# A change to a kernel

A Trainium2 kernel in raw Bass. Each change is traced through the code before it is run; then its result is given, and at the end why.

## The inputs

From the reference program:

~~~python
kernel_name = 'mk_sandwich_d1_jaxref_r8_a41854'
_drawn_inputs = setup_inputs
def setup_inputs(seed: int=0):
    np.random.seed(seed)
    _w = jnp.asarray
    def _L0_attn_setup():
        import jax, jax.numpy as jnp
        import numpy as np
        from jax import lax
        D_MODEL = 128
        STATE_DIM = 64
        BATCH = 4
        SEQ_LEN = 1024
        def _cayley_eigenvalues(a_params, n):
            half = n // 2
            a_full = jnp.zeros((n,), dtype=a_params.dtype)
            a_full = a_full.at[1:half + 1].set(a_params)
            a_full = a_full.at[half + 1:].set(-a_params[::-1][:n - half - 1])
            a_hat = jnp.fft.fft(a_full)
            omega = jnp.imag(a_hat)
            ones = jnp.ones_like(omega)
            num = lax.complex(ones, -omega)
            den = lax.complex(ones, omega)
            return num / den
        key = jax.random.key(seed)
        k1, k2, k3, k4 = jax.random.split(key, 4)
        u = jax.random.normal(k1, (BATCH, SEQ_LEN, D_MODEL), dtype=jnp.float32)
        a_params = jax.random.normal(k2, (STATE_DIM // 2,), dtype=jnp.float32) * 0.1
        B_w = jax.random.normal(k3, (STATE_DIM, D_MODEL), dtype=jnp.float32) / np.sqrt(D_MODEL)
        C_w = jax.random.normal(k4, (D_MODEL, STATE_DIM), dtype=jnp.float32) / np.sqrt(STATE_DIM)
        D = jnp.ones((D_MODEL,), dtype=jnp.float32)
        return {'u': u, 'a_params': a_params, 'B_w': B_w, 'C_w': C_w, 'D': D}
    _L0_attn_in = _L0_attn_setup()
    def _L0_ffn_setup():
        import jax, jax.numpy as jnp
        import numpy as np
        B, S, H = (2, 128, 128)
        E, F = (8, 512)
        GATE_TEMP = 0.1
        key = jax.random.key(seed)
        ks = jax.random.split(key, 6)
        s_h = 1.0 / np.sqrt(H)
        s_f = 1.0 / np.sqrt(F)
        return {'hidden_states': jax.random.normal(ks[0], (B, S, H), dtype=jnp.float32), 'w_router': jax.random.normal(ks[1], (H, E), dtype=jnp.float32) * s_h, 'w_gating': jax.random.normal(ks[2], (H, E), dtype=jnp.float32) * s_h, 'w_gate': jax.random.normal(ks[3], (E, H, F), dtype=jnp.float32) * s_h, 'w_up': jax.random.normal(ks[4], (E, H, F), dtype=jnp.float32) * s_h, 'w_down': jax.random.normal(ks[5], (E, F, H), dtype=jnp.float32) * s_f}
    _L0_ffn_in = _L0_ffn_setup()
    _d = {'L0_attn_u': _L0_attn_in['u'], 'L0_attn_a_params': _L0_attn_in['a_params'], 'L0_attn_B_w': _L0_attn_in['B_w'], 'L0_attn_C_w': _L0_attn_in['C_w'], 'L0_attn_D': _L0_attn_in['D'], 'L0_ffn_w_router': _L0_ffn_in['w_router'], 'L0_ffn_w_gating': _L0_ffn_in['w_gating'], 'L0_ffn_w_gate': _L0_ffn_in['w_gate'], 'L0_ffn_w_up': _L0_ffn_in['w_up'], 'L0_ffn_w_down': _L0_ffn_in['w_down']}
    _x0 = _d['L0_attn_u']
    _d['L0_attn_u'] = jax.random.normal(jax.random.fold_in(jax.random.key(seed), 1), (16, 512, 128), dtype=_x0.dtype)
    del _x0
    return _d
def setup_inputs(seed=0):
    import zlib
    import numpy as np
    out = dict(_drawn_inputs(seed))
    spreads = {'L0_attn_D': (1.0, 0.2)}
    factors = {}
    for name, (base, spread) in spreads.items():
        noise = np.random.default_rng([zlib.crc32(name.encode()), seed]).standard_normal(out[name].shape)
        drawn = base * np.exp(spread * noise) if base else spread * noise
        out[name] = jnp.asarray(drawn.astype(out[name].dtype))
    for name, factor in factors.items():
        out[name] = (out[name] * factor).astype(out[name].dtype)
    return out
~~~

## The kernel

This version passes the check below. Parts that the changes do not touch are left out, as marked.

~~~python
from contextlib import ExitStack
import numpy as np
import concourse.bass as bass
from concourse import mybir
P = 128
NCHUNK, SEQ, D = 16, 512, 128
NT = SEQ // P
NS = 64
E, F = 8, 512
NB = F // P
UNITS = E * NB
WCOLS = 3 * F
LAG = 4
RING = 5
GATE_SHARP = 10.0
PIECES = WCOLS // F
PE_PIECES = 9
STEP = 16
X_AT = {"load_x": 0, "stats_x": 4, "norm_x": 6, "scale_x_a": 9, "scale_x_b": 10, "block_x": 11, "hi_x": 16, "du": 17,
        "lo_x": 17, "bu": 19, "move_b": 19, "merge": 19, "enter_cos": 20, "enter_sin": 21, "scan": 22, "leave": 23,
        "move_sines": 24, "fold": 24, "hi_w": 25, "lo_w": 26, "c": 28, "y": 30, "block_y": 31}
Y_AT = {"stats_y": 6, "norm_y": 8, "z_a": 11, "z_b": 12, "residual": 12, "stats_x1": 14, "norm_x1": 15, "scale_x1_a": 18,
        "scale_x1_b": 19, "block_xe": 20, "hi_xe": 25, "lo_xe": 26, "logits": 28, "softmax": 29, "peak": 30, "silus": 31}
FIRST_X_AT = {"scale_x_a": 1, "scale_x_b": 2, "turn_x": 3, "hi_x": 4, "du": 4, "lo_x": 5, "bu": 7, "move_b": 7, "merge": 8, "enter_cos": 9, "enter_sin": 9, "scan": 10,
              "leave": 11, "move_sines": 12, "fold": 12, "hi_w": 13, "lo_w": 13, "c": 15, "y": 16}
FIRST_Y_AT = {"turn_y": 17, "stats_y": 17, "var_y": 18, "rstd_y": 18, "own_residual": 20, "stats_x1": 21, "var_x1": 22,
              "rstd_x1": 22, "shift_x1": 23, "scale_x1_a": 24, "scale_x1_b": 25, "turn_xe": 26, "hi_xe": 27, "lo_xe": 28,
              "logits": 29, "softmax": 30, "peak": 31}
SECOND_X_AT = {"stats_x": 5, "norm_x": 6, "scale_x_a": 11, "scale_x_b": 12, "block_x": 13, "hi_x": 18, "du": 19, "lo_x": 19,
               "bu": 22, "move_b": 22, "merge": 22, "enter_cos": 23, "enter_sin": 24, "scan": 25, "leave": 26, "move_sines": 27, "fold": 27, "hi_w": 28, "lo_w": 29, "c": 31}
LATE_Y_AT = {"y": 0, "block_y": 1}
OWN_AT = {"exps": 0, "products": 2, "weights": 3}
FIRST_OWN_AT = {"softmax": 1, "peak": 2, "silus": 3, "exps": 4, "products": 6, "weights": 7, "weigh": 11}
FIRST_HALF, SECOND_HALF = slice(0, SEQ // 2), slice(SEQ // 2, SEQ)
SECOND_OWN_AT = {"silus": 0, "exps": 1, "products": 2, "weights": 3}
FIN_AT = {"fin_turn": 7, "fin_stats": 13, "fin_norm": 18, "fin_a": 21, "fin_b": 22, "fin_add": 23}
def stages(b):
    if b == 0:
        return [(1, FIRST_X_AT), (1, FIRST_Y_AT), (2, SECOND_X_AT)]
    if b == 1:
        return [(2, LATE_Y_AT), (2, Y_AT), (3, X_AT)]
    return [(c, at) for c, at in ((b + 1, Y_AT), (b + 2, X_AT)) if c < NCHUNK]
LN_EPS = 1e-5
MIX_EPS = 1e-9
HALF = SEQ // 2
WARM = 5
LATE_SPLITS = (3, 4, 5, 8, 9, 11, 13, 14, 15, 17, 19, 21, 23, 26, 27)
SMALL = 32
PROJ = P + D + 2 * E
STORED = 16 * (D // SMALL)
X1S = 3
POOL_LO = (1, 3)
def on_pool(k):
    return k % 4 in POOL_LO
N_POOL_LO = sum(on_pool(k) for k in range(UNITS))
N_DVE_LO = UNITS - N_POOL_LO
def slot(c, k):
    return (UNITS * c + k) % RING
def lo_count(k):
    return sum(on_pool(j) == on_pool(k) for j in range(k + 1))
def build(nc, x_in, proj_in, angles_in, d_in, wgate_in, wup_in, wdown_in, out):
    f32, f32r = mybir.dt.float32, mybir.dt.float32r
    ALU, ACT, AX = mybir.AluOpType, mybir.ActivationFunctionType, mybir.AxisListType
    x_tok = x_in.rearrange("b (j p) d -> b p j d", p=P)
    out_tok = out.rearrange("b (j p) d -> b p j d", p=P)
    wdown_v = wdown_in.rearrange("e (b p) h -> e p b h", p=P)
    out_dram = nc.dram_tensor("out_scratch", [SEQ, D], f32, kind="Internal").ap()
    cw_dram = nc.dram_tensor("cw_scratch", [2, E, SEQ], f32, kind="Internal").ap()
    xn_dram = nc.dram_tensor("xn_scratch", [D, SEQ], f32, kind="Internal").ap()
    y_dram = nc.dram_tensor("y_scratch", [SEQ, D], f32, kind="Internal").ap()
    xe_dram = nc.dram_tensor("xe_scratch", [D, SEQ], f32, kind="Internal").ap()
    with ExitStack() as ctx:
        def sb(name, shape, dt=f32):
            return ctx.enter_context(nc.sbuf_tensor(name, shape, dt))
        def ps(name):
            return ctx.enter_context(nc.psum_tensor(name, [P, SEQ], f32))
        def sem(name):
            return ctx.enter_context(nc.semaphore(name))
        ident = sb("ident", [P, P])
        half = sb("half", [P, 2 * NT])
        pair_mean = sb("pair_mean", [P, 2 * NT, 2])
        stats13 = sb("stats13", [P, 2 * NT, 6])
        mv2 = sb("mv2", [P, NT, 2])
        minus = sb("minus", [P, P], f32r)
        angles = sb("angles", [NS // 2, P + 1])
        d_col = sb("d_col", [P, 1])
        w_hi, w_lo = sb("w_hi", [P, E, WCOLS], f32r), sb("w_lo", [P, E, WCOLS], f32r)
        stage = sb("stage", [P, 2, WCOLS])
        xe_hi, xe_lo = sb("xe_hi", [P, 2, SEQ], f32r), sb("xe_lo", [P, 2, SEQ], f32r)
        gate = sb("gate", [P, 2, SEQ])
        hid = sb("hid", [P, RING, SEQ])
        hid_hi, hid_lo = sb("hid_hi", [P, RING, SEQ], f32r), sb("hid_lo", [P, RING, SEQ], f32r)
        cw_b = sb("cw_b", [P, 4, SEQ])
        y_part = sb("y_part", [P, 2, SEQ])
        acc = sb("acc", [P, 2, SEQ])
        act_hi, act_lo = sb("act_hi", [P, SEQ], f32r), sb("act_lo", [P, SEQ], f32r)
        x_sb, xn = sb("x_sb", [P, 2, NT, D]), sb("xn", [P, NT, D])
        y_sb = sb("y_sb", [P, SEQ])
        v_sb, sum_sb = sb("v_sb", [P, SEQ]), sb("sum_sb", [P, SEQ])
# ... lines 100 to 136 left out
        cw_stored, cw_spread = sem("cw_stored"), [sem(f"cw_spread{i}") for i in range(4)]
# ... lines 138 to 141 left out
        parts_ready, sines_moved = sem("parts_ready"), sem("sines_moved")
# ... lines 143 to 145 left out
        bu_ready, w_ready, mixed_ready, y_ready = sem("bu_ready"), sem("w_ready"), sem("mixed_ready"), sem("y_ready")
# ... lines 147 to 149 left out
        logits_ready, raw_read, lg_ready, silus_ready = sem("logits_ready"), sem("raw_read"), sem("lg_ready"), sem("silus_ready")
        cw_ready, cw_t_ready, gate_scaled = sem("cw_ready"), sem("cw_t_ready"), sem("gate_scaled")
        x_stat, x_link, x_rstd, x1n_ready = sem("x_stat"), sem("x_link"), sem("x_rstd"), sem("x1n_ready")
        x_blocked, x_stored, xt_loaded = sem("x_blocked"), sem("x_stored"), sem("xt_loaded")
# ... lines 154 to 170 left out
        def lo_home(n):
            return (g_ps[0], u_ps[0], y_ps[0])[n % 3]
        diag = y_sb[:, 0:D]
        y_home = (n_ps, u_ps[1], m_ps, g_ps[1])
        SOFT_LINKS, ADDS = 8, E - 1
        LAST_LO_POOL, LAST_LO_DVE = UNITS - 2, UNITS - 1
        def for_chunks(body):
            for c in range(NCHUNK):
                body(c, c % 2, c == 0, c == NCHUNK - 1)
        block = ctx.enter_context(nc.Block())
        @block.sync
        def _(sp):
            def load_x(c):
                if c >= 2:
                    sp.wait_ge(x1_ready, c - 1)
                sp.dma_start(x_sb[:, c % 2], x_tok[c]).then_inc(x_loaded[c % 2], 16)
# ... lines 187 to 192 left out
            def load_expert(e):
                s = e % 2
                wait_staged(e, 0)
                sp.dma_start(stage[:, s, 0:F], wgate_in[e]).then_inc(w_loaded[s][0], 16)
                wait_staged(e, 1)
                sp.dma_start(stage[:, s, F:2 * F], wup_in[e]).then_inc(w_loaded[s][1], 16)
                wait_staged(e, 2)
                sp.dma_start(stage[:, s, 2 * F:].rearrange("p (b h) -> p b h", b=NB),
                             wdown_v[e]).then_inc(w_loaded[s][2], 16)
            def store_cw(c, par):
                sp.wait_ge(cw_t_ready, c + 1)
                sp.dma_start(cw_dram[par], cw_t[0:E, :]).then_inc(cw_stored, 16)
            def spread_cw(c, par, e, first):
# ... lines 206 to 211 left out
            def to_tokens(dram, src, done):
                blocks = dram.rearrange("(b c) (a r) -> a c b r", c=SMALL, r=SMALL)
                for a in range(D // SMALL):
                    sp.dma_start(blocks[a], src[a * SMALL:(a + 1) * SMALL, :].rearrange("c (b r) -> c b r", r=SMALL)
                                 ).then_inc(done, 16)
            def to_features(dram, src, done):
                blocks = dram.rearrange("(a r) (j b c) -> b r j a c", r=SMALL, j=NT, c=SMALL)
                for b in range(P // SMALL):
                    sp.dma_start(blocks[b], src[b * SMALL:(b + 1) * SMALL, :].rearrange("r (j a c) -> r j a c", j=NT, c=SMALL)
                                 ).then_inc(done, 16)
            def store_fin(c):
                sp.wait_ge(fin_turned, c + 1)
                if c > 0:
                    sp.wait_ge(fin_loaded, 16 * c)
                to_tokens(out_dram, acc_t, fin_stored)
            def load_fin(c):
                sp.wait_ge(fin_stored, STORED * (c + 1))
                if c > 0:
                    sp.wait_ge(fin_z, c)
                sp.dma_start(ffn[:], out_dram.rearrange("(j p) d -> p j d", p=P)).then_inc(fin_loaded, 16)
            def store_x_blocks(c):
                sp.wait_ge(x_blocked, c - 1)
                if c > 2:
                    sp.wait_ge(xt_loaded, 16 * (c - 2))
                to_features(xn_dram, mix_t, x_stored)
            def load_x_feat(c):
                sp.wait_ge(x_stored, STORED * (c - 1))
                if c > 2:
                    sp.wait_ge(act_lo_ready, 2 * c - 3)
                    sp.wait_ge(du_ready, c - 1)
                if c > 3:
                    sp.wait_ge(xe_lo_ready, c - 1)
                sp.dma_start(feat[:], xn_dram).then_inc(xt_loaded, 16)
            def store_y_blocks(c):
                sp.wait_ge(y_blocked, c - 1)
                if c > 2:
                    sp.wait_ge(y_loaded, 16 * (c - 2))
                to_tokens(y_dram, mix_t, y_stored)
            def load_y_tok(c):
                sp.wait_ge(y_stored, STORED * (c - 1))
                if c > 2:
                    sp.wait_ge(z_ready, c - 2)
                sp.dma_start(y_tok[:], y_dram.rearrange("(j p) d -> p j d", p=P)).then_inc(y_loaded, 16)
            def store_xe_blocks(c):
                sp.wait_ge(xe_blocked, c - 1)
                if c > 2:
                    sp.wait_ge(xet_loaded, 16 * (c - 2))
                to_features(xe_dram, acc_t, xe_stored)
            def load_xe_feat(c):
                sp.wait_ge(xe_stored, STORED * (c - 1))
                if c + 1 < NCHUNK:
                    sp.wait_ge(act_lo_ready, 2 * c + 1)
                    sp.wait_ge(du_ready, c + 1)
                sp.dma_start(feat[:], xe_dram).then_inc(xet_loaded, 16)
            def store_out(c):
                sp.wait_ge(fin_ready, c + 1)
                sp.dma_start(out_tok[c], o_sb[:]).then_inc(out_free, 16)
            sp.dma_start(angles[:], angles_in).then_inc(angle_loaded, 16)
            load_x(0)
            sp.dma_start(proj, proj_in).then_inc(small_loaded, 16)
            sp.dma_start(d_col[:], d_in).then_inc(small_loaded, 16)
            for e in range(2):
                load_expert(e)
            load_x(1)
            for e in range(2, 5):
                load_expert(e)
            def body(c, par, first, last):
                if c != 1 and c + 2 < NCHUNK:
                    load_x(c + 2)
                store_cw(c, par)
                for e in range(E):
                    spread_cw(c, par, e, first)
                    if e == 3 and not first:
                        store_fin(c - 1)
                        load_fin(c - 1)
                    if e == 3 and first:
                        load_expert(5)
                    if e == 4 and first:
                        load_expert(6)
                    if e == 4 and c + 2 < NCHUNK:
                        store_x_blocks(c + 2)
                        load_x_feat(c + 2)
                    if e == 5 and first:
                        load_expert(7)
                    if e == 7 and not first and not last:
                        store_xe_blocks(c + 1)
                        load_xe_feat(c + 1)
                if not first:
                    store_out(c - 1)
                if first:
                    load_x(3)
                if c + 2 < NCHUNK:
                    store_y_blocks(c + 2)
                    load_y_tok(c + 2)
            for_chunks(body)
            sp.wait_ge(end_pair, 1)
            sp.dma_start(out_tok[NCHUNK - 1][:, 0:NT // 2], o_sb[:, 0:NT // 2]).then_inc(out_free, 16)
            sp.wait_ge(fin_ready, NCHUNK)
            sp.dma_start(out_tok[NCHUNK - 1][:, NT // 2:], o_sb[:, NT // 2:]).then_inc(out_free, 16)
            sp.wait_ge(out_free, 16 * (NCHUNK + 2))
            sp.wait_ge(cw_stored, 16 * NCHUNK)
        @block.tensor
        def _(pe):
            def exact(dst, w_h, w_l, x_h, x_l, start=True, stop=True):
                nc.tensor.matmul(dst, w_h, x_h, start=start, stop=False)
                nc.tensor.matmul(dst, w_h, x_l, start=False, stop=False)
                return nc.tensor.matmul(dst, w_l, x_h, start=False, stop=stop)
            def turn(dst, src):
                for j in range(NT):
                    last = nc.tensor.transpose(dst[:, j * P:(j + 1) * P], src(j), ident[:])
                return last
            def make_lo(n):
                e, cols = n // PIECES, slice(n % PIECES * F, (n % PIECES + 1) * F)
                dst = lo_home(n)
                pe.wait_ge(w_hi_done, n + 1)
                if n >= 3:
                    pe.wait_ge(w_lo_act, n - 2)
                nc.tensor.matmul(dst[:], ident[:], stage[:, e % 2, cols], start=True, stop=False)
                nc.tensor.matmul(dst[:], minus[:], w_hi[:, e, cols], start=False, stop=True).then_inc(lo_made, 1)
            def early_turn_x(tiles):
                pe.wait_ge((x_pair, xn_ready)[tiles[0] // 2], 1)
                for j in tiles:
                    last = nc.tensor.transpose(n_ps[:, j * P:(j + 1) * P], xn[:, j, :], ident[:])
                return last
            def early_bu(cols):
                pe.wait_ge(x_copied, 1 if cols == FIRST_HALF else 2)
                return nc.tensor.matmul(m_ps[:, cols], proj[:, 0:P], hid[:, 0, cols], start=True, stop=True)
            def early_skip(tiles):
                for j in tiles:
                    nc.tensor.matmul(y_home[j][:, 0:P], hid[:, 0, j * P:(j + 1) * P], diag, start=True, stop=False)
            def early_c(tiles):
                for j in tiles:
                    last = nc.tensor.matmul(y_home[j][:, 0:P], v_sb[:, j * P:(j + 1) * P], proj[:, P:P + D],
                                            start=False, stop=True)
                    if j == 2:
                        last.then_inc(mixed_ready, 1)
                return last
            def early_turn_xe(dst, tiles):
                for i, j in enumerate(tiles):
                    last = nc.tensor.transpose(dst[:, i * P:(i + 1) * P], xn[:, j, :], ident[:])
                return last
            def keep_warm(n):
                for i in range(n):
                    last = nc.tensor.matmul(y_ps[1][:, 0:2 * P].rearrange("p (a b) -> p a b", a=2), ident[:],
                                            ident[:].unsqueeze(1).broadcast_to([P, 2, P]), start=True, stop=True)
                return last
            def mix_bu(c):
                pe.wait_ge(y_ready, c)
                if c == 1:
                    pe.wait_ge(xe_hi_ready, 1)
# ... lines 362 to 372 left out
            def first_turn_x():
                pe.wait_ge(xn_ready, 2)
                pe.wait_ge(raw_read, 1)
                turn(n_ps, lambda j: xn[:, j, :]).then_inc(xn_turned, 1)
            def first_turn_y():
                pe.wait_ge(y_ready, 2)
                turn(n_ps, lambda j: y_sb[:, j * P:(j + 1) * P]).then_inc(y_turned, 1)
            def first_turn_xe():
                pe.wait_ge(x1n_ready, 1)
                turn(n_ps, lambda j: xn[:, j, :]).then_inc(xe_turned, 1)
# ... lines 383 to 511 left out
            def body(c, par, first, last):
                for k in range(UNITS):
# ... lines 514 to 528 left out
                    for m, at in stages(c):
                        if k == at.get("bu"):
                            mix_bu(m)
                        if k == at.get("c"):
# ... lines 533 to 537 left out
                        if k == at.get("turn_xe"):
                            first_turn_xe()
                        if k == at.get("logits"):
                            mix_logits(m)
            for_chunks(body)
# ... lines 543 to 548 left out
        def _(act):
            def round_piece(e, i):
                act.wait_ge(w_loaded[e % 2][i], 16 * (e // 2 + 1))
                cols = slice(i * F, (i + 1) * F)
                nc.scalar.activation(w_hi[:, e, cols], stage[:, e % 2, cols], ACT.Copy).then_inc(w_hi_done, 1)
            def keep_lo(n):
                e, cols = n // PIECES, slice(n % PIECES * F, (n % PIECES + 1) * F)
                act.wait_ge(lo_made, n + 1)
                nc.scalar.activation(w_lo[:, e, cols], lo_home(n)[:], ACT.Copy).then_inc(w_lo_act, 1)
            def early_norm_x(tiles):
                for j in tiles:
                    last = nc.scalar.activation(xn[:, j, :], x_sb[:, 0, j, :], ACT.Identity, bias=shift[:, j:j + 1],
                                                scale=rstd[:, j:j + 1])
                last.then_inc((x_pair, xn_ready)[tiles[0] // 2], 1)
            def early_copy_x(cols):
                nc.scalar.activation(hid[:, 0, cols], n_ps[:, cols], ACT.Copy).then_inc(x_copied, 1)
            def early_diag():
                nc.scalar.activation(diag, ident[:], ACT.Copy, scale=d_col[:]).then_inc(diag_ready, 1)
            def early_hi_xe(h):
                act.wait_ge((xe_half_turned, xe_turned)[h], 1)
                nc.scalar.activation(xe_hi[:, 0, (FIRST_HALF, SECOND_HALF)[h]], (n_ps, m_ps)[h][:, 0:HALF],
                                     ACT.Copy).then_inc((xe_half_hi, xe_hi_ready)[h], 1)
# ... lines 571 to 599 left out
            def mix_move_b(c):
                act.wait_ge(bu_ready, c + 1)
                nc.scalar.activation(b_small, m_ps[NS:P, :], ACT.Copy).then_inc(b_moved, 1)
            def mix_move_sines(c):
                act.wait_ge(parts_ready, c)
                nc.scalar.activation(w_sin, m_ps[NS:P, :], ACT.Copy).then_inc(sines_moved, 1)
            def mix_hi_w(c):
                act.wait_ge(w_ready, c + 1)
                nc.scalar.activation(act_hi[0:NS, :], v_sb[0:NS, :], ACT.Copy).then_inc(act_hi_ready, 1)
            def mix_z(c, tiles):
                if tiles[0] == 0:
                    act.wait_ge(shift_ready, c)
                    if c >= X1S:
                        act.wait_ge(fin_ready, c - X1S + 1)
                for j in tiles:
                    last = nc.scalar.activation(x1[:, c % X1S, j, :], y_tok[:, j, :], ACT.Identity,
                                                bias=shift[:, j:j + 1], scale=rstd[:, j:j + 1])
                if tiles[-1] == NT - 1:
                    last.then_inc(z_ready, 1)
# ... lines 619 to 628 left out
            def mix_hi_xe(c):
# ... lines 630 to 634 left out
                nc.scalar.activation(xe_hi[:, c % 2, :], src[:], ACT.Copy).then_inc(xe_hi_ready, 1)
            def mix_silus(c):
                act.wait_ge(lg_ready, c + 1)
                nc.scalar.activation(e_neg[:], lg[:], ACT.Silu, bias=-1.0)
                nc.scalar.activation(e_pos[:], lg[:], ACT.Silu, bias=1.0, scale=-1.0).then_inc(silus_ready, 1)
# ... lines 640 to 648 left out
            def silu(c, k, first):
                act.wait_ge(g_done, UNITS * c + k + 1)
                if not (first and k < 2):
                    act.wait_ge(hid_ready, UNITS * c + k - 1)
                nc.scalar.activation(gate[:, k % 2, :], g_ps[k % 2][:], ACT.Silu).then_inc(gate_ready, 1)
            def hid_high(c, k, first):
                act.wait_ge(hid_ready, UNITS * c + k + 1)
                if not (first and k < RING):
                    act.wait_ge(down_done, UNITS * c + k + 1 - RING)
                nc.scalar.activation(hid_hi[:, slot(c, k), :], hid[:, slot(c, k), :], ACT.Copy).then_inc(hi_ready, 1)
            act.wait_ge(const_ready, 4)
            nc.scalar.activation(ang[:, 6:7], ident[:, 0:1], ACT.Silu)
            nc.scalar.activation(minus[:], ident[:], ACT.Copy, scale=-1.0).then_inc(minus_ready, 1)
            act.wait_ge(small_loaded, 32)
            nc.scalar.activation(proj[:, P + D + E:], proj[:, P + D + E:], ACT.Copy, scale=GATE_SHARP).then_inc(gate_scaled, 1)
            nc.scalar.activation(proj_hi[:, 0:NS], proj[:, 0:NS], ACT.Copy)
            nc.scalar.activation(proj_hi[:, P:], proj[:, P:P + D], ACT.Copy)
            nc.scalar.activation(proj_lo[:, NS:P], proj[:, 0:NS], ACT.Copy)
            act.wait_ge(gate_scaled, 1)
            nc.scalar.activation(router[:, 0, :], proj[:, P + D:], ACT.Copy).then_inc(proj_split, 1)
            round_piece(0, 0)
            act.wait_ge(x_shift, 1)
            early_norm_x((0, 1))
            early_norm_x((2, 3))
            keep_lo(0)
            act.wait_ge(xn_turned, 1)
            early_copy_x(FIRST_HALF)
            early_copy_x(SECOND_HALF)
            round_piece(0, 1)
            early_diag()
            round_piece(0, 2)
            keep_lo(1)
            round_piece(1, 0)
            round_piece(1, 1)
            keep_lo(2)
            keep_lo(3)
            round_piece(1, 2)
            round_piece(2, 0)
            keep_lo(4)
            keep_lo(5)
            round_piece(2, 1)
            keep_lo(6)
            round_piece(2, 2)
            early_hi_xe(0)
            keep_lo(7)
            keep_lo(8)
            def body(c, par, first, last):
                for k in range(UNITS):
                    if first and k == 1:
                        early_hi_xe(1)
                    silu(c, k, first)
                    if k >= 1:
                        hid_high(c, k - 1, first)
                    elif not first:
                        hid_high(c - 1, UNITS - 1, False)
                    if first and k in LATE_SPLITS:
                        n = PE_PIECES + LATE_SPLITS.index(k)
                        round_piece(n // PIECES, n % PIECES)
                    if first and k == FIRST_OWN_AT["silus"]:
                        mix_silus(0)
                    if c == 1 and k == SECOND_OWN_AT["silus"]:
                        mix_silus(1)
                    for m, at in stages(c):
                        if k == at.get("z_a"):
                            mix_z(m, (0, 1))
                        if k == at.get("z_b"):
                            mix_z(m, (2, 3))
                        if k == at.get("scale_x_a"):
                            mix_scale_x(m, (0, 1))
                        if k == at.get("scale_x_b"):
                            mix_scale_x(m, (2, 3))
                        if k == at.get("hi_x"):
                            mix_hi_x(m)
                        if k == at.get("du"):
                            mix_du(m)
                        if k == at.get("move_b"):
                            mix_move_b(m)
                        if k == at.get("move_sines"):
                            mix_move_sines(m)
                        if k == at.get("hi_w"):
                            mix_hi_w(m)
                        if k == at.get("scale_x1_a"):
                            mix_scale_x1(m, (0, 1))
                        if k == at.get("scale_x1_b"):
                            mix_scale_x1(m, (2, 3))
                        if k == at.get("hi_xe"):
                            mix_hi_xe(m)
                        if k == at.get("silus"):
                            mix_silus(m)
                    if not first:
                        if k == FIN_AT["fin_a"]:
                            fin_scale(c - 1, (0, 1))
                        if k == FIN_AT["fin_b"]:
                            fin_scale(c - 1, (2, 3))
            for_chunks(body)
            hid_high(NCHUNK - 1, UNITS - 1, False)
        @block.vector
        def _(dve):
            def measure(src, st, link):
                for j in range(NT):
                    last = nc.vector.bn_stats(st[:, j, :], src(j))
                last.then_inc(link, 1)
            def mean_var_1(st, m, ve, link, at):
                dve.wait_ge(link, at + 1)
                nc.vector.tensor_tensor(m[:], st[:, :, 1:3], st[:, :, 4:6], ALU.add)
                nc.vector.tensor_tensor(ve[:], st[:, :, 1], st[:, :, 4], ALU.subtract).then_inc(link, 1)
            def mean_var_2(m, ve, link, at):
                dve.wait_ge(link, at + 2)
                nc.vector.tensor_tensor(m[:], m[:], pair_mean[:, 0:m.shape[1]], ALU.mult)
                nc.vector.scalar_tensor_tensor(out=ve[:], in0=ve[:], scalar=0.25, in1=ve[:], op0=ALU.mult,
                                               op1=ALU.mult).then_inc(link, 1)
            def mean_var_3(m, ve, link, at):
                dve.wait_ge(link, at + 3)
                return nc.vector.scalar_tensor_tensor(out=ve[:], in0=m[:, :, 1], scalar=LN_EPS, in1=ve[:],
                                                      op0=ALU.add, op1=ALU.add)
            def mean_var(st, m, ve, link, at):
                mean_var_1(st, m, ve, link, at)
                mean_var_2(m, ve, link, at)
                return mean_var_3(m, ve, link, at)
            def shifts(dst, m, r):
                return nc.vector.scalar_tensor_tensor(out=dst, in0=m[:, :, 0], scalar=-1.0, in1=r[:],
                                                      op0=ALU.mult, op1=ALU.mult)
# ... lines 771 to 776 left out
            def early_moments(tiles):
                at = marks[0]
                mean_var(stats13[:, tiles], mv13[:, tiles], var_eps13[:, tiles], head_link, at - 1).then_inc(var_ready, 1)
                marks[0] += 2
            def first_var(n):
                mean_var(stats, mv, var_eps, first_link, 3 * (n - 1)).then_inc(var_ready, 1)
            def first_residual():
                dve.wait_ge(rstd_ready, 6)
                shifts(y_shift[:, 1], mv, rstd).then_inc(shift_ready, 1)
                for j in range(NT):
                    last = nc.vector.scalar_tensor_tensor(out=x1[:, 1, j, :], in0=n_ps[:, j * P:(j + 1) * P],
                                                          scalar=rstd[:, j:j + 1], in1=x_sb[:, 1, j, :],
                                                          op0=ALU.mult, op1=ALU.add)
                last.then_inc(x1_ready, 1)
            def scan_link(c, n):
                return 3 + 2 * (c - 1) + n
            def early_shift_x():
                dve.wait_ge(rstd_ready, 1)
                shifts(shift[:], mv, rstd).then_inc(x_shift, 1)
            def block_x(c):
                dve.wait_ge(xn_ready, c + 1)
                if c > 2:
                    dve.wait_ge(x_stored, STORED * (c - 2))
                if c > 2:
                    dve.wait_ge(y_stored, STORED * (c - 2))
                nc.vector.transpose(mix_t[:], xn[:].rearrange("p j d -> p (j d)")).then_inc(x_blocked, 1)
            def block_y(c):
                dve.wait_ge(y_ready, c + 1)
                dve.wait_ge(x_stored, STORED * (c - 1))
                nc.vector.transpose(mix_t[:], y_sb[:]).then_inc(y_blocked, 1)
            def block_xe(c):
                dve.wait_ge(x1n_ready, c)
                dve.wait_ge(fin_stored, STORED * (c - 1))
                if c > 2:
                    dve.wait_ge(xe_stored, STORED * (c - 2))
                nc.vector.transpose(acc_t[:], xn[:].rearrange("p j d -> p (j d)")).then_inc(xe_blocked, 1)
            def mix_lo_x(c):
                dve.wait_ge(act_hi_ready, 2 * c - 1)
                if c == 1:
                    dve.wait_ge(du_ready, 1)
                src = n_ps if c == 1 else feat
                nc.vector.tensor_tensor(act_lo[:], src[:], act_hi[:].bitcast(f32), ALU.subtract).then_inc(act_lo_ready, 1)
            def mix_merge(c):
                dve.wait_ge(b_moved, c)
                nc.vector.tensor_tensor(m_ps[0:NS, :], m_ps[0:NS, :], b_small, ALU.add).then_inc(bu_merged, 1)
            def mix_enter_cos(c):
                dve.wait_ge(bu_merged, c)
                if c == 1:
                    dve.wait_ge(cw_t_ready, 1)
                nc.vector.tensor_tensor(v_sb[0:NS, :], m_ps[0:NS, :], trig[0:NS, :], ALU.mult)
            def mix_enter_sin(c):
                nc.vector.tensor_tensor(v_sb[NS:P, :], m_ps[0:NS, :], trig[NS:P, :], ALU.mult).then_inc(mix_link, 1)
            def mix_scan(c):
                dve.wait_ge(mix_link, scan_link(c, 1))
                nc.vector.tensor_tensor_scan(sum_sb[:], v_sb[:], v_sb[:], 0.0, ALU.add, ALU.bypass).then_inc(mix_link, 1)
            def mix_leave(c):
                dve.wait_ge(mix_link, scan_link(c, 2))
                nc.vector.tensor_tensor(m_ps[:], sum_sb[:], trig[:], ALU.mult).then_inc(parts_ready, 1)
            def mix_fold(c):
                dve.wait_ge(sines_moved, c)
                nc.vector.tensor_tensor(v_sb[0:NS, :], m_ps[0:NS, :], w_sin, ALU.add).then_inc(w_ready, 1)
            def mix_lo_w(c):
                dve.wait_ge(w_ready, c + 1)
                dve.wait_ge(act_hi_ready, 2 * c)
                nc.vector.tensor_tensor(act_hi[NS:P, :], v_sb[0:NS, :], act_hi[0:NS, :].bitcast(f32),
                                        ALU.subtract).then_inc(act_lo_ready, 1)
            def mix_y(c):
                dve.wait_ge(mixed_ready, c + 1)
                nc.vector.tensor_tensor(y_sb[:], m_ps[:], y_sb[:], ALU.add).then_inc(y_ready, 1)
            def mix_stats_y(c):
                if c == 1:
                    dve.wait_ge(y_turned, 2)
                    measure(lambda j: n_ps[:, j * P:(j + 1) * P], stats, first_link)
                else:
                    dve.wait_ge(y_loaded, 16 * (c - 1))
                    measure(lambda j: y_tok[:, j, :], stats, stat_ready)
            def mix_stats_x1(c):
                dve.wait_ge(x1_ready, c + 1)
                measure(lambda j: x1[:, c % X1S, j, :], stats, first_link if c == 1 else stat_ready)
            def shift_x1(c):
                dve.wait_ge(rstd_ready, 5 + 2 * c)
                shifts(shift[:], mv, rstd).then_inc(x1_shift_ready, 1)
            def mix_lo_xe(c):
                dve.wait_ge(xe_hi_ready, c + 1)
                src = n_ps if c == 1 else feat
                nc.vector.tensor_tensor(xe_lo[:, c % 2, :], src[:], xe_hi[:, c % 2, :].bitcast(f32),
                                        ALU.subtract).then_inc(xe_lo_ready, 1)
            def groups(t):
                return t[:].rearrange("p j r e -> p (j r) e")
            def wide(t, n):
                return t.unsqueeze(2).broadcast_to([P, t.shape[1], n])
            def mix_softmax_in(c):
                dve.wait_ge(logits_ready, c + 1)
                for q in range(P // SMALL):
                    last = nc.vector.transpose(sum_sb[q * SMALL:(q + 1) * SMALL, 0:P], n_ps[0:SMALL, q * P:(q + 1) * P])
                last.then_inc(raw_read, 1)
                dve.wait_ge(raw_read, c + 1)
                parts = sum_sb[:, 0:P].rearrange("p (j h q) -> p j h q", h=2, q=2 * E)
                nc.vector.tensor_tensor(lg[:].rearrange("p j r e -> p j (r e)"), parts[:, :, 0, :], parts[:, :, 1, :],
                                        ALU.add).then_inc(soft_link, 1)
            def mix_peak(c):
                at, pair = SOFT_LINKS * c, "p j r -> p (j r)"
                dve.wait_ge(soft_link, at + 1)
                nc.vector.tensor_reduce(out=gmax[:].rearrange(pair), in_=groups(lg), op=ALU.max,
                                        axis=AX.X).then_inc(soft_link, 1)
                dve.wait_ge(soft_link, at + 2)
                nc.vector.tensor_tensor(groups(lg), groups(lg), wide(gmax[:].rearrange(pair), E),
                                        ALU.subtract).then_inc(lg_ready, 1)
            def mix_exps(c):
                at = SOFT_LINKS * c + 2
                dve.wait_ge(silus_ready, c + 1)
                nc.vector.reciprocal(e_pos[:], e_pos[:]).then_inc(soft_link, 1)
                dve.wait_ge(soft_link, at + 1)
                nc.vector.scalar_tensor_tensor(out=groups(lg), in0=groups(e_neg), scalar=-1.0, in1=groups(e_pos),
                                               op0=ALU.mult, op1=ALU.mult).then_inc(soft_link, 1)
            def mix_products(c):
                at = SOFT_LINKS * c + 4
                dve.wait_ge(soft_link, at)
                nc.vector.tensor_tensor(pr[:], lg[:, :, 0, :], lg[:, :, 1, :], ALU.mult)
# ... lines 896 to 900 left out
            def mix_weights(c):
# ... lines 902 to 915 left out
                for q in range(P // SMALL):
                    last = nc.vector.transpose(cw_t[:, q * P:(q + 1) * P], v_sb[q * SMALL:(q + 1) * SMALL, 0:P])
                last.then_inc(cw_t_ready, 1)
            def fin_turn(c, par):
                dve.wait_ge(part_added, ADDS * (c + 1))
# ... lines 921 to 926 left out
            def fin_stats(c):
                dve.wait_ge(fin_loaded, 16 * (c + 1))
                measure(lambda j: ffn[:, j, :], stats2, fin_stat)
# ... lines 930 to 936 left out
            def fin_mean_var_last():
                mean_var(stats2, mv2, var_eps2, fin_link, 0).then_inc(fin_var, 1)
# ... lines 939 to 965 left out
            def mark(ins):
                marks[0] += 1
                ins.then_inc(head_link, 1)
                return marks[0]
# ... lines 970 to 1002 left out
            def square_norm():
                then(nc.vector.tensor_tensor(norm, low[:, 2, 2:3], low[:, 2, 2:3], ALU.mult))
                links[0] += 1
                nc.vector.scalar_tensor_tensor(out=norm, in0=low[:, 1, 2:3], scalar=low[:, 1, 2:3], in1=norm,
                                               op0=ALU.mult, op1=ALU.add).then_inc(trig_link, 1)
            def to_unit(n):
                dve.wait_ge(trig_link, links[0])
                then(nc.vector.tensor_scalar(norm, norm, -1.0, 2.0, ALU.mult, ALU.add))
                then(nc.vector.tensor_scalar(low[:, :, n:n + 1], low[:, :, n:n + 1], norm, None, ALU.mult))
# ... lines 1012 to 1050 left out
            def square(t):
                return t.rearrange("p (a b) -> p a b", b=STEP)
            def coarse_by(t, h):
                return t[:, h, 0:STEP].unsqueeze(2).broadcast_to([P, STEP, STEP])
            def fine_by(h):
                return low[:, h, 0:STEP].unsqueeze(1).broadcast_to([P, STEP, STEP])
            def products(t):
                nc.vector.tensor_tensor(square(part_a), coarse_by(t, 0), fine_by(1), ALU.mult)
                return nc.vector.tensor_tensor(square(part_b), coarse_by(t, 1), fine_by(2), ALU.mult)
# ... lines 1060 to 1065 left out
            def enter(cols):
                return nc.vector.tensor_tensor(v_sb[:, cols], m_ps[:, cols], trig[:, cols], ALU.mult)
            def run_sum(cols, begin):
                return nc.vector.tensor_tensor_scan(mix_t[:, cols], v_sb[:, cols], v_sb[:, cols], begin, ALU.add, ALU.bypass)
            def leave(cols):
                return nc.vector.tensor_tensor(v_sb[:, cols], mix_t[:, cols], trig[:, cols], ALU.mult)
            def add_z(j):
                return nc.vector.scalar_tensor_tensor(out=x1[:, 0, j, :], in0=y_home[j][:, 0:P],
                                                      scalar=rstd[:, j:j + 1], in1=x_sb[:, 0, j, :], op0=ALU.mult, op1=ALU.add)
            def keep_shift(tiles):
                return nc.vector.scalar_tensor_tensor(out=y_shift[:, 0, tiles], in0=mv[:, tiles, 0], scalar=-1.0,
                                                      in1=rstd[:, tiles], op0=ALU.mult, op1=ALU.mult)
            def scale_x1(j):
                return nc.vector.tensor_scalar(xn[:, j, :], x1[:, 0, j, :], mv[:, j, 0:1], rstd[:, j:j + 1], ALU.subtract,
                                               ALU.mult)
            def lo_xe(src, cols):
                return nc.vector.tensor_tensor(xe_lo[:, 0, cols], src[:, 0:HALF], xe_hi[:, 0, cols].bitcast(f32),
                                               ALU.subtract)
# ... lines 1084 to 1097 left out
            dve.wait_ge(head_link, summed)
            leave(FIRST_HALF).then_inc(w_half, 1)
            dve.wait_ge(trig_link, links[0])
            then(products(steps_a))
            nc.vector.tensor_tensor(trig[:, SECOND_HALF], part_a, part_b, ALU.add).then_inc(trig_ready, 1)
            dve.wait_ge(trig_ready, 1)
            enter(SECOND_HALF).then_inc(bu_read, 1)
            dve.wait_ge(y_half_made, 1)
            nc.vector.bn_stats(stats[:, 0, :], y_home[0][:, 0:P])
            mark(nc.vector.bn_stats(stats[:, 1, :], y_home[1][:, 0:P]))
            early_moments(slice(0, 2))
            dve.wait_ge(bu_read, 1)
            summed = mark(run_sum(SECOND_HALF, mix_t[:, HALF - 1:HALF]))
            dve.wait_ge(head_link, summed)
            leave(SECOND_HALF).then_inc(w_ready, 1)
            dve.wait_ge(rstd_ready, 2)
            early_one = mark(add_z(0))
            early_two = mark(add_z(1))
            keep_shift(slice(0, 2))
            dve.wait_ge(head_link, early_one)
            nc.vector.bn_stats(stats[:, 0, :], x1[:, 0, 0, :])
            dve.wait_ge(head_link, early_two)
            nc.vector.bn_stats(stats[:, 1, :], x1[:, 0, 1, :])
            dve.wait_ge(y_turned, 1)
            nc.vector.bn_stats(stats[:, 2, :], y_home[2][:, 0:P])
            mark(nc.vector.bn_stats(stats[:, 3, :], y_home[3][:, 0:P]))
            early_moments(slice(0, 4))
            mix_stats_x(1)
            marks[0] += 1
            dve.wait_ge(rstd_ready, 3)
            scale_x1(0)
            scale_x1(1).then_inc(xn_half, 1)
            late_one = mark(add_z(2))
            add_z(3).then_inc(x1_ready, 1)
            dve.wait_ge(head_link, late_one)
            nc.vector.bn_stats(stats[:, 2, :], x1[:, 0, 2, :])
            keep_shift(slice(2, 4)).then_inc(y_ready, 1)
            dve.wait_ge(x1_ready, 1)
            mark(nc.vector.bn_stats(stats[:, 3, :], x1[:, 0, 3, :]))
            early_moments(slice(2, 8))
            dve.wait_ge(xe_half_hi, 1)
            lo_xe(n_ps, FIRST_HALF).then_inc(xe_half_lo, 1)
            dve.wait_ge(rstd_ready, 4)
            scale_x1(2)
            scale_x1(3).then_inc(xn_half, 1)
            def body(c, par, first, last):
                for k in range(UNITS):
                    if first and k == 1:
                        dve.wait_ge(xe_hi_ready, 1)
                        lo_xe(m_ps, SECOND_HALF).then_inc(xe_lo_ready, 1)
                    hidden(c, k, first)
                    if k >= 1:
                        hid_low(c, k - 1, first)
                    elif not first:
                        hid_low(c - 1, UNITS - 1, False)
                    if first and k == 0:
                        dve.wait_ge(rstd_ready, 5)
                        shifts(shift3[:], mv3, rstd3).then_inc(x_shift, 1)
                    if first and k == 2:
                        dve.wait_ge(proj_split, 2)
                        nc.vector.memset(proj_lo[:, 0:NS].bitcast(f32), 0.0)
                        nc.vector.memset(proj_lo[NS:P, P:P + D].bitcast(f32), 0.0)
                    own = FIRST_OWN_AT if first else SECOND_OWN_AT if c == 1 else OWN_AT
                    if k == own.get("softmax"):
                        mix_softmax_in(0)
                    if k == own.get("peak"):
                        mix_peak(0)
                    if k == own["exps"]:
                        mix_exps(c)
                    if k == own["products"]:
                        mix_products(c)
                    if k == own["weights"]:
                        mix_weights(c)
                    if first and k == FIRST_OWN_AT["weigh"]:
                        weigh(0, 0, 0, True)
                    if k % NB == 0 and k >= (12 if first else 8):
                        weigh(c, par, k // NB - 2, first)
                    if k in (0, 4) and not first:
                        weigh(c - 1, 1 - par, E - 2 + k // NB, False)
                    for m, at in stages(c):
                        if k == at.get("own_residual"):
                            first_residual()
                        if k == at.get("stats_y"):
                            mix_stats_y(m)
                        if k == at.get("stats_x"):
                            mix_stats_x(m)
                        if k == at.get("block_x"):
                            block_x(m)
                        if k == at.get("stats_x1"):
                            mix_stats_x1(m)
                        if k == at.get("var_y"):
                            first_var(1)
                        if k == at.get("var_x1"):
                            first_var(2)
                        if k == at.get("shift_x1"):
                            shift_x1(1)
                        if k == at.get("block_xe"):
                            block_xe(m)
                        if k == at.get("lo_xe"):
                            mix_lo_xe(m)
                        if k == at.get("lo_x"):
                            mix_lo_x(m)
                        if k == at.get("merge"):
                            mix_merge(m)
                        if k == at.get("enter_cos"):
                            mix_enter_cos(m)
                        if k == at.get("enter_sin"):
                            mix_enter_sin(m)
                        if k == at.get("scan"):
                            mix_scan(m)
                        if k == at.get("leave"):
                            mix_leave(m)
                        if k == at.get("fold"):
                            mix_fold(m)
                        if k == at.get("lo_w"):
                            mix_lo_w(m)
                        if k == at.get("softmax"):
                            mix_softmax_in(m)
                        if k == at.get("peak"):
                            mix_peak(m)
                        if k == at.get("y"):
                            mix_y(m)
                        if k == at.get("block_y"):
                            block_y(m)
                    if not first:
                        if k == FIN_AT["fin_turn"]:
# ... lines 1224 to 1261 left out
        def _(pool):
            def split_piece(e, i):
                pool.wait_ge(w_hi_done, PIECES * e + i + 1)
                cols = slice(i * F, (i + 1) * F)
                nc.gpsimd.tensor_tensor(w_lo[:, e, cols], stage[:, e % 2, cols], w_hi[:, e, cols].bitcast(f32),
                                        ALU.subtract).then_inc(w_lo_done, 1)
            def early_rstd(n, tiles=slice(0, NT)):
                pool.wait_ge(var_ready, n)
                nc.gpsimd.tensor_tensor(rstd13[:, tiles], var_eps13[:, tiles], half[:, tiles], ALU.pow).then_inc(rstd_ready, 1)
# ... lines 1271 to 1294 left out
            def mix_residual(c):
                pool.wait_ge(z_ready, c - 1)
                nc.gpsimd.tensor_tensor(x1[:, c % X1S], x_sb[:, c % 2], x1[:, c % X1S], ALU.add).then_inc(x1_ready, 1)
# ... lines 1298 to 1308 left out
            def fin_rsqrt_last():
                pool.wait_ge(fin_var, 1)
                nc.gpsimd.tensor_tensor(rstd2[:], var_eps2[:], half[:, 0:NT], ALU.pow).then_inc(fin_rstd, 1)
            def fin_residual(c, par):
                pool.wait_ge(fin_z, c + 1)
                nc.gpsimd.tensor_tensor(o_sb[:], x1[:, c % X1S], o_sb[:], ALU.add).then_inc(fin_ready, 1)
# ... lines 1315 to 1340 left out
            def body(c, par, first, last):
                for k in range(UNITS):
# ... lines 1343 to 1353 left out
                    for m, at in stages(c):
                        if k == at.get("norm_y"):
                            mix_norm(m, 1)
                        if k == at.get("rstd_y"):
                            early_rstd(5)
                        if k == at.get("rstd_x1"):
                            early_rstd(6)
                        if k == at.get("residual"):
                            mix_residual(m)
                        if k == at.get("norm_x"):
                            mix_norm_x(m)
                        if k == at.get("norm_x1"):
                            mix_norm(m, 2)
                    if not first:
# ... lines 1368 to 1389 left out
def kernel(L0_attn_u, L0_attn_a_params, L0_attn_B_w, L0_attn_C_w, L0_attn_D, L0_ffn_w_router, L0_ffn_w_gating,
# ... lines 1391 to 1405 left out
    args = [nc.dram_tensor(n, a.shape, mybir.dt.from_np(a.dtype), kind="ExternalInput").ap() for n, a in arrays.items()]
    args.append(nc.dram_tensor("x_out", (NCHUNK, SEQ, D), mybir.dt.float32, kind="ExternalOutput").ap())
# ... lines 1408 to 1410 left out
~~~

## The check

Each version is built for the chip and then run in the instruction-level simulator with its race detector on. The run must end, and the outputs must be finite and agree with the reference within bounds. A version can fail by a data race, a semaphore race, a deadlock, NaN or inf, wrong values, a read of memory that it has not written, or a refusal by the build. The simulator fills memory that was never written with NaN and refuses most reads of bytes that still belong to an earlier tile.

## Change 1, to the kernel above

~~~diff
--- before.py
+++ after.py
@@ -27,8 +27,11 @@
               "rstd_x1": 22, "shift_x1": 23, "scale_x1_a": 24, "scale_x1_b": 25, "turn_xe": 26, "hi_xe": 27, "lo_xe": 28,
               "logits": 29, "softmax": 30, "peak": 31}
 SECOND_X_AT = {"stats_x": 5, "norm_x": 6, "scale_x_a": 11, "scale_x_b": 12, "block_x": 13, "hi_x": 18, "du": 19, "lo_x": 19,
-               "bu": 22, "move_b": 22, "merge": 22, "enter_cos": 23, "enter_sin": 24, "scan": 25, "leave": 26, "move_sines": 27, "fold": 27, "hi_w": 28, "lo_w": 29, "c": 31}
-LATE_Y_AT = {"y": 0, "block_y": 1}
+               "bu": 22, "move_b": 22, "merge": 22, "enter_cos": 31}
+LATE_X_AT = {"enter_sin": 0, "scan": 1, "leave": 2, "move_sines": 3, "fold": 4, "hi_w": 5, "lo_w": 6, "c": 7, "y": 8,
+             "block_y": 9}
+LATE_Y_AT = {"stats_y": 14, "norm_y": 15, "z_a": 17, "z_b": 18, "residual": 18, "stats_x1": 19, "norm_x1": 20, "scale_x1_a": 22,
+             "scale_x1_b": 23, "block_xe": 24, "hi_xe": 28, "lo_xe": 29, "logits": 29, "softmax": 30, "peak": 31}
 OWN_AT = {"exps": 0, "products": 2, "weights": 3}
 FIRST_OWN_AT = {"softmax": 1, "peak": 2, "silus": 3, "exps": 4, "products": 6, "weights": 7, "weigh": 11}
 FIRST_HALF, SECOND_HALF = slice(0, SEQ // 2), slice(SEQ // 2, SEQ)
@@ -38,7 +41,7 @@
     if b == 0:
         return [(1, FIRST_X_AT), (1, FIRST_Y_AT), (2, SECOND_X_AT)]
     if b == 1:
-        return [(2, LATE_Y_AT), (2, Y_AT), (3, X_AT)]
+        return [(2, LATE_X_AT), (2, LATE_Y_AT), (3, X_AT)]
     return [(c, at) for c, at in ((b + 1, Y_AT), (b + 2, X_AT)) if c < NCHUNK]
 LN_EPS = 1e-5
 MIX_EPS = 1e-9
@@ -284,6 +287,9 @@
                     if e == 3 and not first:
                         store_fin(c - 1)
                         load_fin(c - 1)
+                    if e == 3 and c == 1:
+                        store_y_blocks(2)
+                        load_y_tok(2)
                     if e == 3 and first:
                         load_expert(5)
                     if e == 4 and first:
@@ -300,7 +306,7 @@
                     store_out(c - 1)
                 if first:
                     load_x(3)
-                if c + 2 < NCHUNK:
+                if 0 < c < NCHUNK - 2:
                     store_y_blocks(c + 2)
                     load_y_tok(c + 2)
             for_chunks(body)
@@ -706,8 +712,8 @@
                         round_piece(n // PIECES, n % PIECES)
                     if first and k == FIRST_OWN_AT["silus"]:
                         mix_silus(0)
-                    if c == 1 and k == SECOND_OWN_AT["silus"]:
-                        mix_silus(1)
+                    if c in (1, 2) and k == SECOND_OWN_AT["silus"]:
+                        mix_silus(c)
                     for m, at in stages(c):
                         if k == at.get("z_a"):
                             mix_z(m, (0, 1))
@@ -834,6 +840,8 @@
                 nc.vector.tensor_tensor(m_ps[:], sum_sb[:], trig[:], ALU.mult).then_inc(parts_ready, 1)
             def mix_fold(c):
                 dve.wait_ge(sines_moved, c)
+                if c == 2:
+                    dve.wait_ge(cw_t_ready, 2)
                 nc.vector.tensor_tensor(v_sb[0:NS, :], m_ps[0:NS, :], w_sin, ALU.add).then_inc(w_ready, 1)
             def mix_lo_w(c):
                 dve.wait_ge(w_ready, c + 1)
@@ -1157,7 +1165,7 @@
                         dve.wait_ge(proj_split, 2)
                         nc.vector.memset(proj_lo[:, 0:NS].bitcast(f32), 0.0)
                         nc.vector.memset(proj_lo[NS:P, P:P + D].bitcast(f32), 0.0)
-                    own = FIRST_OWN_AT if first else SECOND_OWN_AT if c == 1 else OWN_AT
+                    own = FIRST_OWN_AT if first else SECOND_OWN_AT if c in (1, 2) else OWN_AT
                     if k == own.get("softmax"):
                         mix_softmax_in(0)
                     if k == own.get("peak"):
~~~

### Trace

1. The hunks, in order.
 - Tables: `SECOND_X_AT` now ends at `"enter_cos": 31`. `LATE_X_AT` carries chunk 2 from `enter_sin` to `block_y` over units 0 to 9 of body 1. `LATE_Y_AT` replaces `Y_AT` there with later units and no `silus`. Touched, among others: v_sb, sum_sb, m_ps, act_hi, y_sb, mix_t, stats, shift, xn, x1.
 - `stages(1)` becomes `(2, LATE_X_AT), (2, LATE_Y_AT), (3, X_AT)`.
 - SP: the y store and load of chunk 2 (mix_t, y_dram, y_tok) go to body 1, e == 3.
 - SP: the tail guard becomes `0 < c < NCHUNK - 2`.
 - ACT: `mix_silus(c)` at unit 0 for c in (1, 2).
 - DVE: `mix_fold(2)` gains `dve.wait_ge(cw_t_ready, 2)`.
 - DVE: c == 2 uses `SECOND_OWN_AT`.

2. Is each chunk 2 step still issued exactly once? Body 0 issues stats_x to enter_cos. Body 1 issues enter_sin 0, scan 1, leave 2, move_sines 3, fold 4, hi_w 5, lo_w 6, c 7, y 8, block_y 9, then stats_y 14 to peak 31. `silus` comes at body 2, unit 0. Compared with the old keys, none is lost and none doubled. In body 2, `Y_AT` serves chunk 3, so `mix_silus(3)` at 31 follows `mix_silus(2)` at 0.

3. The scan across the body border. `enter_cos(2)` waits `bu_merged` 2 and writes v_sb[0:64]; `enter_sin(2)` writes v_sb[64:128] and increments `mix_link`. `scan_link(2, 1)` is 3+2+1 = 6, `scan_link(2, 2)` is 7, and the relative order of increments is unchanged. At body 0, unit 31, peak(1) precedes enter_cos(2), because the FIRST_Y entry is earlier in the list. Does softmax(1) collide over sum_sb? It writes sum_sb at unit 30 and its add reads it. `mix_peak` waits `soft_link` at+1, so that add has finished before the scan writes sum_sb at body 1, unit 1.

4. v_sb between scan and fold. At body 1, exps(1) is at unit 1, products(1) at 2, weights(1) at 3, each before the stages of its unit. `mix_weights(1)` ends with transposes that read `v_sb[..., 0:P]`. Could it destroy enter data still needed? The scan read v_sb at unit 1, and `mix_leave(2)` at unit 2 waits `mix_link` 7, which the scan posts on completion. So v_sb is dead by unit 3. In the other direction, fold at unit 4 overwrites v_sb[0:64], and the new wait demands the transposes' `cw_t_ready` increment: weights(0) gives 1, weights(1) gives 2. Fold is after weights on the same queue, so the wait is satisfiable. The hazard closes on that line.

5. Do weights(1) or its scratch disturb sum_sb, or w_sin? Leave read sum_sb at unit 2 and nothing reads it for chunk 2 afterwards. The definition of `w_sin` and the body of `mix_weights` are partly left out. ACT writes w_sin at unit 3 after `parts_ready` 2, while DVE may be in weights(1); an alias with v_sb or cw_t would matter, but no printed line shows one. This stays a residual risk.

6. Fold to y. `move_sines` needs `parts_ready` 2 (leave 1, leave 2). Fold brings `w_ready` to 3: early leave 1, fold(1) 2, fold(2) 3; `mix_hi_w(2)` and `mix_lo_w(2)` wait for 3. `act_hi_ready` runs hi_x(1), hi_w(1), hi_x(2), hi_w(2) = 4 = 2*c. `mix_lo_w(2)` posts `act_lo_ready` 4. mix_c is on PE at unit 7, y on DVE at 8 with `mixed_ready` 3. Does unit 7 on PE starve a DVE unit at or before 6? DVE reaches lo_w after hidden(1, 6), whose PE work belongs to earlier units; the exact PE pipeline is left out. Every dependency goes from a smaller unit to an equal or larger one, so no printed cycle exists.

7. m_ps and act_hi against chunk 3. hi_x(3) is at 16, du(3) at 17, bu(3) at 19; mix_c(2) is at 7 and y(2) at 8. `mix_bu(3)` waits `y_ready` 3: keep_shift 1, y(1) 2, y(2) 3. Thus m_ps is read by mix_y(2) before PE rewrites it. du(3) writes y_sb after block_y(2) in schedule; its waits are left out, and the old order was the same.

8. mix_t and the SP queue, the likeliest cycle. block_y(2) at unit 9 waits `y_ready` 3 and `x_stored` STORED*1 (from body 0). block_x(3) at 11 waits `y_stored` STORED*1. SP in body 1: store_cw(1) waits `cw_t_ready` 2 (unit 3); spreads 0 to 3 follow, slot 3's old content being weighed at unit 4; store_fin(0) needs fin_turn at unit 7; then `store_y_blocks(2)` needs unit 9. Only afterwards does e == 4 call `store_x_blocks(3)`, which needs block_x(3). So SP issues the y stores before it can block on block_x(3). Had the call stayed at the end of body 0, SP would have waited there before store_cw(1); the move removes that. load_x(3) still precedes it, so stats_x(3) at unit 4 is fed.

9. Are the spreads late? weigh e of chunk 1 is at units 8, 12, 16, 20, 24, 28; spread 4 is needed at 24 and comes after the y traffic triggered at unit 9. `load_x_feat(3)` waits `act_lo_ready` 3 and `du_ready` 2, both from body 0. No loop back forms.

10. Shared statistics. Old order in body 1: stats_x(3) 4, stats_y(2) 6, stats_x1(2) 14. New: 4, 14, 19. Pool: 6, 15, 20 against 6, 8, 15. ACT: scale_x 9, 10, then z 17, 18, then scale_x1 22, 23. Counting waits meet the same increments in the same order. xn: scale_x(3), block_x(3) at 11, scale_x1(2), block_xe(2) at 24, unchanged.

11. The late y tail. stats_y(2) waits `y_loaded` 16, issued at e == 3. `mix_z(2)` writes x1 slot 2. block_xe(2) waits `x1n_ready` 2 and `fin_stored` STORED*1. At e == 7, `load_xe_feat(2)` waits `act_lo_ready` 5 and `du_ready` 3, met by lo_x(3) and du(3) at 17. hi_xe 28, lo_xe 29, logits 29, softmax 30, peak 31 follow in dependency order. load_x(4) in body 2 waits `x1_ready` 3, given by residual(2).

12. SP tail: c = 0 skipped, c = 1 takes chunk 3, c = 13 takes 15, c = 14 none. The store set is chunks 2 to 15, each once.

13. Body 2's own steps. peak(2) posts `lg_ready` 3 at body 1, unit 31; silus(2) waits for 3 at ACT unit 0; exps(2) at DVE unit 1 waits `silus_ready` 3; products 2, weights 3. `soft_link` order stays SOFT_LINKS*2 onward. Weights(2) is still at unit 3 as in `OWN_AT`, so store_cw(2) and weigh at unit 8 keep their slack.

14. Weighing: no printed fault remains. The riskiest new access is fold(2) writing v_sb just behind the weight transposes of chunk 1, closed by `dve.wait_ge(cw_t_ready, 2)`, with leave's `mix_link` wait closing the scan side. The unseen home of w_sin and unseen waits in mix_weights leave a race as the main alternative. The forecast is a pass.

Verdict before the run: it passes the check (chance of passing: 76 in 100).

### Result

The version passed the check.

## Why change 1 passed

A near version failed with a data race:

~~~text
RaceCondition: Single-core race (core 0)
WRITE(v_sb) without proper synchronization with prior op READ(v_sb) which is DVE instruction #258, but this WRITE is only synchronized with DVE instructions through #257.
Prior Instruction I-12453 : DVE StreamTranspose wait:S[cw_stored]>=16 out=[dt.float32@acc_t_set:[[512, 32], [1, 128]]] in=[dt.float32@v_sb_set:[[512, 32], [1, 128]]] 
Current Instruction I-12458 : DVE TensorTensor wait:S[sines_moved]>=2 out=[dt.float32@v_sb_set:[[512, 64], [1, 512]]] in=[dt.float32@m_ps_set:[[512, 64], [1, 512]], dt.float32@sum_sb_set:[[512, 64], [1, 512]]] op=AluOpType.add  update:S[w_ready]++1
~~~

From that version to this one:

~~~diff
--- before.py
+++ after.py
@@ -29,7 +29,7 @@
 SECOND_X_AT = {"stats_x": 5, "norm_x": 6, "scale_x_a": 11, "scale_x_b": 12, "block_x": 13, "hi_x": 18, "du": 19, "lo_x": 19,
                "bu": 22, "move_b": 22, "merge": 22, "enter_cos": 31}
-LATE_X_AT = {"enter_sin": 0, "scan": 1, "leave": 2, "move_sines": 3, "fold": 3, "hi_w": 4, "lo_w": 5, "c": 7, "y": 8,
+LATE_X_AT = {"enter_sin": 0, "scan": 1, "leave": 2, "move_sines": 3, "fold": 4, "hi_w": 5, "lo_w": 6, "c": 7, "y": 8,
              "block_y": 9}
-LATE_Y_AT = {"stats_y": 13, "norm_y": 14, "z_a": 17, "z_b": 18, "residual": 18, "stats_x1": 19, "norm_x1": 20, "scale_x1_a": 22,
+LATE_Y_AT = {"stats_y": 14, "norm_y": 15, "z_a": 17, "z_b": 18, "residual": 18, "stats_x1": 19, "norm_x1": 20, "scale_x1_a": 22,
              "scale_x1_b": 23, "block_xe": 24, "hi_xe": 28, "lo_xe": 29, "logits": 29, "softmax": 30, "peak": 31}
 OWN_AT = {"exps": 0, "products": 2, "weights": 3}
@@ -288,4 +288,7 @@
                         store_fin(c - 1)
                         load_fin(c - 1)
+                    if e == 3 and c == 1:
+                        store_y_blocks(2)
+                        load_y_tok(2)
                     if e == 3 and first:
                         load_expert(5)
@@ -304,5 +307,5 @@
                 if first:
                     load_x(3)
-                if c + 2 < NCHUNK:
+                if 0 < c < NCHUNK - 2:
                     store_y_blocks(c + 2)
                     load_y_tok(c + 2)
@@ -711,5 +714,5 @@
                         mix_silus(0)
                     if c in (1, 2) and k == SECOND_OWN_AT["silus"]:
-                        mix_silus(1)
+                        mix_silus(c)
                     for m, at in stages(c):
                         if k == at.get("z_a"):
@@ -838,4 +841,6 @@
             def mix_fold(c):
                 dve.wait_ge(sines_moved, c)
+                if c == 2:
+                    dve.wait_ge(cw_t_ready, 2)
                 nc.vector.tensor_tensor(v_sb[0:NS, :], m_ps[0:NS, :], w_sin, ALU.add).then_inc(w_ready, 1)
             def mix_lo_w(c):
~~~

The easiest place to break is `v_sb`. In body 1, unit 3, `mix_weights(1)` ends with transposes that read `v_sb[q * SMALL:(q + 1) * SMALL, 0:P]`, and `mix_fold(2)` then overwrites `v_sb[0:NS, :]`. `sines_moved` 2 leads back only to `mix_leave(2)` at unit 2, before those transposes. `dve.wait_ge(cw_t_ready, 2)` closes the gap: the last transpose of `mix_weights(1)` posts that value.

The near version had `"fold": 3` and no such wait. Its message shows the gap: I-12458 waits for `sines_moved` 2 alone and is ordered only through DVE #257, while StreamTranspose I-12453 is #258. Here fold is also one unit later; whether that move alone would be enough was not run.

The deciding rule comes from the message: issue order on DVE does not count as order between a read and a later overwrite. The Trainium skill says the DVE drain does not make a same-engine read-after-write safe; it gives no measurement for this direction.

In the kernel before the change, fold(2) stood at body 0, unit 27, twenty units after `mix_weights(0)`, and `mix_enter_cos(1)` had already waited for `cw_t_ready` 1. Later chunks were likely ordered through `store_cw`, the spreads and `weigh`, whose lines are partly left out.

On a chip. No chip run of this version is shown, and a pass in the simulator leaves that open.

The trace in hindsight. The forecast was right. Step 4 decided it: it paired the fold with the transposes of chunk 1 and closed the pair with the `cw_t_ready` wait, which is the pair the near version's message names.

Step 5 is false in "nothing reads it for chunk 2 afterwards", said of `sum_sb`. The message lists `sum_sb_set` as an input of the fold, so `w_sin` lies in that storage. The access is still ordered: `mix_leave(2)` posts `parts_ready` 2 after reading `sum_sb`, and `mix_move_sines(2)` waits for it.

The message thus settles the home of `w_sin` left open in steps 5 and 14. Steps 5, 6 and 7 rested in part on left-out lines (`mix_weights`, the PE pipeline, `mix_du`); the pass showed no fault there.

To carry over. When a step that overwrites a shared scratch tensor is moved close behind a reader on the same DVE queue, check that some wait before the overwrite covers the reader's own completion, and not merely an earlier instruction's.
